# A change to a kernel

A Trainium2 kernel in raw Bass for eight cores. Each change is traced through the code before it is run; then its result is given, and at the end why.

## The inputs

From the reference program:

~~~python
kernel_name = 'mk_sandwich_d1_jaxref_1024_f8de48'
def setup_inputs(seed: int = 0):
    np.random.seed(seed)
    _w = jnp.asarray
    def _L0_attn_setup():
        import math
        import jax, jax.numpy as jnp
        import numpy as np
        NUM_HEAD = 16
        BLOCK_SIZE = 2048
        def get_slopes(n):
            def pow2(n):
                start = 2 ** (-2 ** (-(math.log2(n) - 3)))
                return [start * start ** i for i in range(n)]
            if math.log2(n).is_integer():
                return pow2(n)
            c = 2 ** math.floor(math.log2(n))
            return pow2(c) + get_slopes(2 * c)[0::2][:n - c]
        key = jax.random.key(seed)
        ks = jax.random.split(key, 5)
        B, T, C = (4, 2048, 1024)
        x = jax.random.normal(ks[0], (B, T, C), dtype=jnp.float32)
        Wq = 0.02 * jax.random.normal(ks[1], (C, C), dtype=jnp.float32)
        Wk = 0.02 * jax.random.normal(ks[2], (C, C), dtype=jnp.float32)
        Wv = 0.02 * jax.random.normal(ks[3], (C, C), dtype=jnp.float32)
        Wo = 0.02 * jax.random.normal(ks[4], (C, C), dtype=jnp.float32)
        return {'x': x, 'Wq': Wq, 'Wk': Wk, 'Wv': Wv, 'Wo': Wo}
    _L0_attn_in = _L0_attn_setup()
    def _L0_ffn_setup():
        import jax, jax.numpy as jnp
        import numpy as np
        E = 8
        TOP_K = 2
        LN_EPS = 1e-05
        def _layernorm(x, g, b):
            mu = jnp.mean(x, axis=-1, keepdims=True)
            var = jnp.var(x, axis=-1, keepdims=True)
            return (x - mu) * jax.lax.rsqrt(var + LN_EPS) * g + b
        key = jax.random.key(seed)
        ks = jax.random.split(key, 4)
        B, T, H, HF = (4, 2048, 1024, 2048)
        s_in = 1.0 / np.sqrt(H)
        s_hid = 1.0 / np.sqrt(HF)
        return {'x': jax.random.normal(ks[0], (B, T, H), dtype=jnp.float32), 'ln_g': jnp.ones((H,), dtype=jnp.float32), 'ln_b': jnp.zeros((H,), dtype=jnp.float32), 'rW': jax.random.normal(ks[1], (H, E), dtype=jnp.float32) * s_in, 'rb': jnp.zeros((E,), dtype=jnp.float32), 'W1': jax.random.normal(ks[2], (E, H, HF), dtype=jnp.float32) * s_in, 'b1': jnp.zeros((E, HF), dtype=jnp.float32), 'W2': jax.random.normal(ks[3], (E, HF, H), dtype=jnp.float32) * s_hid, 'b2': jnp.zeros((E, H), dtype=jnp.float32)}
    _L0_ffn_in = _L0_ffn_setup()
    _d = {
        "L0_attn_x": _L0_attn_in["x"],
        "L0_attn_Wq": _L0_attn_in["Wq"],
        "L0_attn_Wk": _L0_attn_in["Wk"],
        "L0_attn_Wv": _L0_attn_in["Wv"],
        "L0_attn_Wo": _L0_attn_in["Wo"],
        "L0_ffn_ln_g": _L0_ffn_in["ln_g"],
        "L0_ffn_ln_b": _L0_ffn_in["ln_b"],
        "L0_ffn_rW": _L0_ffn_in["rW"],
        "L0_ffn_rb": _L0_ffn_in["rb"],
        "L0_ffn_W1": _L0_ffn_in["W1"],
        "L0_ffn_b1": _L0_ffn_in["b1"],
        "L0_ffn_W2": _L0_ffn_in["W2"],
        "L0_ffn_b2": _L0_ffn_in["b2"],
    }
    _x0 = _d["L0_attn_x"]
    _d["L0_attn_x"] = jax.random.normal(jax.random.fold_in(jax.random.key(seed), 1), (8, 2048, 1024), dtype=_x0.dtype)
    del _x0
    return _d
~~~

## The kernel

This version passes the check below. Parts that the changes do not touch are left out, as marked.

~~~python
import math
import contextlib
import numpy as np
import concourse.bass as bass
import concourse.mybir as mybir
from concourse.bass_utils import run_bass_kernel_spmd
F32 = mybir.dt.float32
BF16 = mybir.dt.bfloat16
U8 = mybir.dt.uint8
I32 = mybir.dt.int32
U32 = mybir.dt.uint32
AF = mybir.ActivationFunctionType
# ... lines 13 to 15 left out
NH = 16
HD = 64
E = 8
HF = 2048
EPS = 1e-5
# ... lines 21 to 27 stand in the diff
    m = {}
    col = 0
    for h in range(NH):
        qw = QW[h]
        for qb in range(T // qw):
            qe = qb * qw + qw - 1
            for kb in range(qe // 128 + 1):
                m[(h, qb, kb)] = col
                col += 1
# ... lines 37 to 58 stand in the diff
AR_OB = 155648
# ... lines 60 to 66 stand in the diff
        return [start * start ** i for i in range(m)]
    if math.log2(n).is_integer():
        return pow2(n)
    c = 2 ** math.floor(math.log2(n))
    return pow2(c) + _slopes(2 * c)[0::2][:n - c]
def build_core_program(T=2048):
    assert T == BLK
    TC = T // 128
    QC = T // 512
    NB = 23
    NCH = 4
    NTAB = E * NCH * 128
    FAR = 1 << 20
    ZROW = 520
    SLOTS = E * BLK
    nc = bass.Bass("TRN2", target_bir_lowering=False)
    x_in = nc.dram_tensor("x", [T, C], F32, kind="ExternalInput").ap()
    Wq = nc.dram_tensor("Wq", [C, C], F32, kind="ExternalInput").ap()
    Wk = nc.dram_tensor("Wk", [C, C], F32, kind="ExternalInput").ap()
    Wv = nc.dram_tensor("Wv", [C, C], F32, kind="ExternalInput").ap()
    Wo = nc.dram_tensor("Wo", [C, C], F32, kind="ExternalInput").ap()
    W1 = nc.dram_tensor("W1", [E, C, HF], F32, kind="ExternalInput").ap()
    W2 = nc.dram_tensor("W2", [E, HF, C], F32, kind="ExternalInput").ap()
    b2v = nc.dram_tensor("b2", [E, C], F32, kind="ExternalInput").ap()
    rWv = nc.dram_tensor("rW", [C, E], F32, kind="ExternalInput").ap()
    lgb = nc.dram_tensor("lgb", [128, 2 * CCH], F32, kind="ExternalInput").ap()
    b1r = nc.dram_tensor("b1r", [128, FCH * E], F32, kind="ExternalInput").ap()
    rbc = nc.dram_tensor("rbc", [128, E], F32, kind="ExternalInput").ap()
    amap, acols = _acol_map(T)
    alibi_in = nc.dram_tensor("alibi", [128, acols], F32, kind="ExternalInput").ap()
    nmask_in = nc.dram_tensor("nmask", [128, 128], BF16, kind="ExternalInput").ap()
    ident_in = nc.dram_tensor("ident", [128, 128], BF16, kind="ExternalInput").ap()
    tri_in = nc.dram_tensor("tri", [128, 256], BF16, kind="ExternalInput").ap()
    rtab_in = nc.dram_tensor("rtab", [128, RT_COLS], F32, kind="ExternalInput").ap()
# ... lines 101 to 107 stand in the diff
    w1rows = W1.rearrange("e c f -> (e c) f")
    w2d = nc.dram_tensor("w2d", [NTAB, 4096], BF16, kind="Internal").ap()
    steps = [(c, pi, kb) for c in range(QC) for pi in range(NH // 2) for kb in range(4 * c + 4)]
    S = len(steps)
    pair_end = {}
    for i, (c, pi, kb) in enumerate(steps):
        if kb == 4 * c + 3:
            pair_end[i] = c * 8 + pi
    NPAIR = QC * 8
    T_HID = 12
# ... lines 118 to 125 stand in the diff
        if n < 72:
            return (n - 40) // 8 % 3, 2, n % 8
        return (n - 72) // 8, 3, n % 8
    def half_slot(k):
        if k < 40:
            return k
        if k < 48:
# ... lines 133 to 141 stand in the diff
            n_kv += 1
            ev_no.append(n_kv)
    es = contextlib.ExitStack()
    with es:
        arena = es.enter_context(nc.sbuf_tensor("arena", [128, AR_TOTAL], U8))
        ar_base = nc.lookup_mloc(arena).addr
        def vt(name, shape, dtype, byte_off):
            return nc.alloc_sbuf_tensor_at(name, shape, dtype, offset=ar_base + byte_off)
        qT = [vt("qT%d" % i, [128, CCH * 512], BF16, AR_Q + i * 8192) for i in range(2)]
        kv_off = [AR_KV, AR_KV + KV_STEP, AR_KV + 2 * KV_STEP, AR_WP]
        kT = [vt("kT%d" % i, [128, CCH * 512], BF16, kv_off[i]) for i in range(QC)]
        vg = [vt("vg%d" % i, [128, 32 * RW], BF16, kv_off[i] + 8192) for i in range(QC)]
        lbr_s = vt("lbr_s", [128, CCH * 128], F32, kv_off[2])
        wp = [vt("wp%d" % i, [128, 4096], BF16, AR_WP + i * 8192) for i in range(6)]
        zTc = [vt("zTc%d" % i, [128, CCH * 512], BF16, off)
               for i, off in enumerate((AR_AT, AR_AT + 8192, AR_H, AR_X1))]
        xpp = vt("xpp", [128, 4096], F32, AR_XPP)
        z1pp = vt("z1pp", [128, 3072], BF16, AR_Z1)
# ... lines 160 to 167 stand in the diff
        zTl = vt("zTl", [128, 4 * C], BF16, AR_ZTL)
        zrow = vt("zrow", [128, 2 * ZROW], I32, AR_ZROW)
        zrowl = vt("zrowl", [128, 4 * ZROW], I32, AR_ZRL)
        hid = [vt("hid%d" % i, [128, FCH * 256], BF16, AR_HID + i * 8192) for i in range(2)]
# ... lines 172 to 177 stand in the diff
        accT = [vt("accT%d" % i, [128, 4 * C], F32, AR_RING + i * 16384) for i in range(4)]
        x1T = [vt("x1T%d" % i, [128, 4 * C], F32, AR_RING + 65536 + i * 16384) for i in range(4)]
        lgb_s = es.enter_context(nc.sbuf_tensor("lgb_s", [128, 2 * CCH], F32))
        rbc_s = es.enter_context(nc.sbuf_tensor("rbc_s", [128, E], F32))
        ident_s = es.enter_context(nc.sbuf_tensor("ident_s", [128, 128], BF16))
        tri_s = es.enter_context(nc.sbuf_tensor("tri_s", [128, 256], BF16))
        rtab_s = es.enter_context(nc.sbuf_tensor("rtab_s", [128, RT_COLS], F32))
        idtab_s = es.enter_context(nc.sbuf_tensor("idtab_s", [128, 17], I32))
        rW_s = es.enter_context(nc.sbuf_tensor("rW_s", [128, CCH * E], F32))
        rWg_s = es.enter_context(nc.sbuf_tensor("rWg_s", [128, CCH * E], BF16))
        b2_s = es.enter_context(nc.sbuf_tensor("b2_s", [8, C], BF16))
# ... lines 189 to 199 stand in the diff
        lgS = es.enter_context(nc.sbuf_tensor("lgS", [128, 4 * 64], F32))
        mskS = es.enter_context(nc.sbuf_tensor("mskS", [128, TC * 16], BF16))
# ... lines 202 to 214 stand in the diff
        PBT = [ps[:, i * 512:(i + 1) * 512].bitcast(BF16) for i in range(8)]
# ... lines 216 to 222 stand in the diff
        s_z3out, s_z3in = sem("s_z3_store"), sem("s_z3_load")
        s_x1st = [sem("s_x1_store0"), sem("s_x1_store1")]
        s_accst = [sem("s_acc_store0"), sem("s_acc_store1")]
        s_pc = [sem("s_precast%d" % i) for i in range(4)]
        s_zi, s_zs = sem("s_zero_rows"), [sem("s_zscatter%d" % i) for i in range(6)]
        s_zg = [sem("s_zg0"), sem("s_zg1")]
        s_b1 = sem("s_b1_of_block")
        s_first = [sem("s_first%d" % i) for i in range(8)]
        s_ring = [sem("s_ring%d" % i) for i in range(16)]
        s_sca = [sem("s_scatter0"), sem("s_scatter1")]
        s_accl = [sem("s_acc_load%d" % i) for i in range(8)]
        s_x1l = [sem("s_x1_load%d" % i) for i in range(4)]
        s_y = sem("s_y_store")
        s_init, s_st0, s_rs0, s_z0 = sem("s_init"), sem("s_st0"), sem("s_rs0"), sem("s_z0")
# ... lines 237 to 245 stand in the diff
        s_mask, s_wd, s_rank, s_slot = sem("s_mask8"), sem("s_wdense"), sem("s_rank"), sem("s_slot")
        s_wT, s_wTc, s_b2, s_d8, s_cnt = sem("s_wT"), sem("s_wTc"), sem("s_b2mix"), sem("s_acc0"), sem("s_count")
        s_rb, s_rbr, s_rwg, s_zin = sem("s_rbias"), sem("s_rbias_done"), sem("s_rwg"), sem("s_zero_init")
        s_tab, s_tz, s_zTev, s_meta = sem("s_tables"), sem("s_tz"), sem("s_zTev"), sem("s_meta")
        s_h, s_gelu, s_w2r, s_o, s_ev = sem("s_h"), sem("s_gelu"), sem("s_w2_read"), sem("s_o"), sem("s_evict")
        s_fst, s_frs, s_ftmp, s_fout = sem("s_fst"), sem("s_frs"), sem("s_ftmp"), sem("s_fout")
        block = es.enter_context(nc.Block())
        def pair_rows(dram, tc, lo, hi):
            return dram[tc * 128:(tc + 2) * 128, lo:hi].rearrange("(two p) c -> p two c", p=128)
        def two(tile, lo):
            return tile[:, lo:lo + 2048].rearrange("p (two q) -> p two q", two=2)
# ... lines 257 to 266 left out
        def st(t, lo, hi):
            return st3[:, t * 40 + lo:t * 40 + hi]
        def zrow_slot(t):
            if t < T_HID:
# ... lines 271 to 286 stand in the diff
            for p in range(2, TC // 2):
                e.wait_ge(s_z0, 2 * p - 2)
                if p >= 4:
# ... lines 290 to 292 left out
            e.wait_ge(s_zin, 1)
            e.dma_start(out=zsd[SLOTS:SLOTS + 128, :], in_=zrow_slot(1)).then_inc(s_zi, 16)
# ... lines 295 to 297 left out
            def x0_in(t):
                i, k = tile_sem(t)
                if t < 2:
                    e.wait_ge(s_z3out, 16)
# ... lines 302 to 327 stand in the diff
                    e.wait_ge(s_x1st[t % 2], 16 * (t // 2))
                e.dma_start(out=x1d[t * 128:(t + 1) * 128, :], in_=x1_slot(t)).then_inc(s_x1st[t % 2], 16)
            def acc_out(t):
                e.wait_ge(s_d8, t + 1)
                if t >= 2:
                    e.wait_ge(s_accst[t % 2], 16 * (t // 2))
                e.dma_start(out=accd[t * 128:(t + 1) * 128, :], in_=x1_slot(t)).then_inc(s_accst[t % 2], 16)
# ... lines 335 to 345 stand in the diff
                    e.dma_start(out=zTc[2][:, :], in_=zt3d[:, :]).then_inc(s_z3in, 16)
                if i == 200:
                    e.wait_ge(s_mm, 96)
                    for t in range(T_HID, TC):
                        x0_in(t)
                for t in range(T_HID):
                    if i == it_at[t] + 9:
                        x1_out(t)
                    if i == it_at[t] + 24:
                        acc_out(t)
                    if 2 <= t and i == it_at[t - 2] + 28:
                        x0_in(t)
            for i in range(4, 8):
                e.wait_ge(s_pv, 2 * S)
# ... lines 360 to 382 left out
        def precast(e, n):
# ... lines 384 to 386 left out
            dst = chunk_view(w2d, n).rearrange("p (fc h) -> p fc h", fc=4)
            src = W2[e_, j * 512:(j + 1) * 512, :].rearrange("(fc p) h -> p fc h", p=128)
            e.dma_start(out=dst, in_=src).then_inc(s_pc[n % 4], 16)
# ... lines 390 to 423 left out
        def pool_program(e):
# ... lines 425 to 430 left out
            e.dma_start(out=rW_s[:, :].rearrange("p (cc e) -> p cc e", cc=CCH),
                        in_=rWv.rearrange("(cc p) e -> p cc e", p=128)).then_inc(s_small, 16)
            e.dma_start(out=b2_s[:, :], in_=b2v[:, :]).then_inc(s_small, 16)
# ... lines 434 to 438 left out
            def zscatter(t):
# ... lines 440 to 442 left out
                for k in range(2):
                    e.indirect_dma_start(
                        out=zsd[:, :],
                        out_offset=bass.IndirectOffsetOnAxis(ap=slotI[:, 2 * t + k:2 * t + k + 1], axis=0),
                        in_=zrow_slot(t), in_offset=None).then_inc(s_zs[i], 16)
# ... lines 448 to 452 left out
            for i in range(N_SLOT):
# ... lines 454 to 457 left out
                if i == S + 2:
                    e.wait_ge(s_pv, 2 * S)
# ... lines 460 to 471 left out
            for i in range(4):
                e.wait_ge(s_pc[i], 16 * E)
            e.wait_ge(s_tab, 1)
            gather_z(e, 0)
            e.wait_ge(s_pv, 2 * S)
# ... lines 477 to 480 left out
            for i in range(2):
                e.wait_ge(s_x1st[i], 16 * (TC // 2))
                e.wait_ge(s_accst[i], 16 * (TC // 2))
            for i in range(4, 8):
                gather_w2(e, 1, i, last_row2)
            for b in range(NB):
                if b >= 1:
                    scatter_o(e, b - 1, 1)
                if b + 2 < NB:
                    gather_z(e, b + 2)
                    e.wait_ge(s_h, FCH * (b + 1))
# ... lines 492 to 494 left out
                if b + 2 < NB:
                    for i in range(4, 8):
                        if i < 7:
                            e.wait_ge(s_w2r, 3 * b + i - 3)
                        else:
                            e.wait_ge(s_o, 2 * b + 2)
# ... lines 501 to 507 stand in the diff
                if tc >= 2:
                    e.wait_ge(s_ev0, tc - 1)
                for cc in range(CCH):
                    ins = e.transpose(PT[tc % 2][:, cc * 128:(cc + 1) * 128],
                                      z1[:, cc * 128:(cc + 1) * 128], ident_s[:, :])
# ... lines 513 to 515 left out
            e.wait_ge(s_small, 32)
            e.wait_ge(s_rwg, 1)
            for cc in range(CCH):
                ins = e.matmul(PB[4][:, 0:E], lbr_s[:, cc * 128:(cc + 1) * 128],
                               rW_s[:, cc * E:(cc + 1) * E], start=(cc == 0), stop=(cc == CCH - 1))
            ins.then_inc(s_rb, 1)
            def proj_mm(n, cc, bank):
                kind, c, r = group(n)
                zt = zTc[min(c, 2)]
                if kind < 2:
                    lw = wp[2 * kind + r // 4][:, cc * 512 + (r % 4) * 128:cc * 512 + (r % 4) * 128 + 128]
# ... lines 527 to 530 left out
                return e.matmul(PB[bank], lw, mv, start=(cc == 0), stop=(cc == CCH - 1))
            for n in range(48):
                kind, c, r = group(n)
                if kind == 0 and r == 0:
# ... lines 535 to 537 left out
                if c == 0 and r % 4 == 0:
                    e.wait_ge(s_w[2 * kind + r // 4], 16)
                if n >= 6:
                    wait_evict(e, n - 6)
                for cc in range(CCH):
# ... lines 543 to 546 left out
                if n >= 16 and n % 4 == 2:
                    transpose0(8 + (n - 16) // 4)
# ... lines 549 to 554 stand in the diff
                n = 48 + k // 2
                if k % 2 == 0:
                    if n >= 50:
                        wait_evict(e, n - 2 if n < 68 else n - 1)
                    if n >= 68:
                        e.wait_ge(s_x1, 1 + max(t for t in range(T_HID) if it_at[t] < i))
                    if n == 72:
                        e.wait_ge(s_z3in, 16)
                for cc in range(4 * (k % 2), 4 * (k % 2) + 4):
                    ins = proj_mm(n, cc, half_bank(n))
                if k % 2 == 1:
                    ins.then_inc(s_mm, 1)
            def scores(i):
                c, pi, kb = steps[i]
                lo = max(0, kb - 4 * c) * 128
                for h in range(2):
# ... lines 571 to 574 left out
                    kc = pi * 512 + kb % 4 * 128
                    ins = e.matmul(PB[2 * (i % 2) + h][:, lo:512],
                                   kT[kb // 4][r0:r0 + 64, kc:kc + 128],
                                   qT[c % 2][r0:r0 + 64, pi * 512 + lo:pi * 512 + 512],
                                   start=True, stop=(kb < 4 * c), tile_position=tile)
                    if kb < 4 * c:
                        ins.then_inc(s_sc, 1)
                if kb >= 4 * c:
                    for h in range(2):
                        e.matmul(PB[2 * (i % 2) + h][:, lo:lo + 128], ident_s[:, :], nmask_s[:, :],
                                 start=False, stop=True).then_inc(s_sc, 1)
            def weighted(i):
                c, pi, kb = steps[i]
                g = c * 8 + pi
                lo = max(0, kb - 4 * c) * 128
                for h in range(2):
                    e.wait_ge(s_ex, 2 * i + h + 1)
# ... lines 592 to 600 stand in the diff
                    if t == 0:
# ... lines 602 to 608 stand in the diff
                        e.wait_ge(s_d8, T_HID)
                    if t < T_HID:
                        for n in range(66, 96):
                            if n in (66, 67) or half_slot(2 * (n - 48) + 1) < it_at[t]:
                                last = n
                        if t == 0:
                            wait_evict(e, 66)
                        wait_evict(e, last)
                b = bank_of(t)
                for cc in range(2 * q, 2 * q + 2):
                    lw = TrAttn[(t // 4) % 2][:, cc * 512 + (t % 4) * 128:cc * 512 + (t % 4) * 128 + 128]
                    for cs in range(2):
                        ins = e.matmul(PB[b + cs], lw, wo[cs][:, cc * 512:cc * 512 + 512],
                                       start=(cc == 0), stop=(cc == CCH - 1))
                if q == 3:
                    ins.then_inc(s_wo, 1)
            def turn(t):
                e.wait_ge(s_x1, t + 1)
                e.wait_ge(s_zp, t + 1)
                for cc in range(CCH):
                    ins = e.transpose(PBT[bank_of(t)][:, cc * 128:(cc + 1) * 128],
                                      zrow_slot(t)[:, cc * 64:(cc + 1) * 64].bitcast(BF16), ident_s[:, :])
                ins.then_inc(s_tr3, 1)
            def logits(t):
                e.wait_ge(s_zTr, t + 1)
                for cc in range(CCH):
                    ins = e.matmul(PB[bank_of(t)][:, 0:E], zTr_slot(t)[:, cc * 128:(cc + 1) * 128],
                                   rWg_s[:, cc * E:(cc + 1) * E],
                                   start=(cc == 0), stop=(cc == CCH - 1))
                ins.then_inc(s_lg, 1)
            def rank(t):
                b = bank_of(t)
                e.wait_ge(s_wd, t + 1)
                e.matmul(PB[b][:, 0:8], tri_s[:, 0:128], mskS[:, t * 16:t * 16 + 8],
                         start=True, stop=False)
                e.matmul(PB[b][:, 0:8], tri_s[:, 128:256], macS[:, t * 8:t * 8 + 8],
                         start=False, stop=True)
                e.transpose(PBT[b][0:8, 512:640], mskS[:, t * 16 + 8:t * 16 + 16],
                            ident_s[:, :]).then_inc(s_rank, 1)
            def b2_mix(t):
                e.wait_ge(s_slot, t + 1)
                if t < T_HID:
                    for n in range(66, 96):
                        if n in (66, 67) or half_slot(2 * (n - 48) + 1) < it_at[t] + 22:
                            last = n
                    wait_evict(e, last)
                for hs in range(2):
                    ins = e.matmul(PB[bank_of(t) + hs], wT_s[0:8, :], b2_s[0:8, hs * 512:(hs + 1) * 512],
                                   start=True, stop=True)
                ins.then_inc(s_b2, 1)
# ... lines 659 to 665 stand in the diff
                        out_proj(t, i - it_at[t])
                    if i == it_at[t] + 14:
                        turn(t)
                    if i == it_at[t] + 16:
                        logits(t)
                    if i == it_at[t] + 20:
                        rank(t)
                    if i == it_at[t] + 22:
# ... lines 674 to 704 left out
            for b in range(NB):
# ... lines 706 to 725 left out
                e.wait_ge(s_gelu, FCH * (b + 1))
                for h in range(2):
                    if b > 0:
                        e.wait_ge(s_ev, 2 * (b - 1) + h + 1)
                    for fc in range(FCH):
# ... lines 731 to 736 left out
                        for hs in range(2):
                            o = (fc % 4) * 1024 + hs * 512
                            ins = e.matmul(PB[2 * h + hs], hid[b % 2][:, fc * 256 + h * 128:fc * 256 + h * 128 + 128],
                                           ring[slot][:, o:o + 512],
                                           start=(fc == 0), stop=(fc == FCH - 1))
# ... lines 742 to 744 left out
        def rsqrt_rows(e, st):
            e.activation(st[:, 14:15], st[:, 13:14], AF.Ln, bias=epsv[:, 0:1], scale=1.0)
            e.drain()
# ... lines 748 to 761 stand in the diff
                evict_q(n, n % 6)
                if n in (1, 3):
# ... lines 764 to 769 stand in the diff
                for h in range(2):
                    e.wait_ge(s_sc, 2 * i + h + 1)
                    if i >= 4:
                        e.wait_ge(s_pv, 2 * (i - 4) + h + 1)
                    qw = QW[2 * pi + h]
                    for a in range(lo // qw * qw, 512, qw):
                        a0 = max(lo, a)
                        ac = amap[(2 * pi + h, (c * 512 + a) // qw, kb)]
                        ins = e.activation(slab[i % 4][:, h * 512 + a0:h * 512 + a + qw],
                                           PB[2 * (i % 2) + h][:, a0:a + qw], AF.Exp,
                                           bias=alibi_s[:, ac:ac + 1], scale=0.125)
# ... lines 781 to 800 left out
            def turned(t):
                e.wait_ge(s_tr3, t + 1)
                e.copy(zTr_slot(t), PBT[bank_of(t)][:, :]).then_inc(s_zTr, 1)
            for i in range(N_SLOT):
                if i < S:
                    exps(i)
                for t in range(T_HID):
                    if i == it_at[t] + 6:
                        rstd1(t)
                    if i == it_at[t] + 10:
                        rstd2(t)
                    if i == it_at[t] + 12:
                        rstd3(t)
                    if i == it_at[t] + 18:
# ... lines 815 to 821 stand in the diff
                    rstd1(k)
                if T_HID <= k - 1 < TC:
                    rstd2(k - 1)
# ... lines 825 to 830 left out
            for b in range(NB):
# ... lines 832 to 834 left out
                for fc in range(FCH):
                    e.wait_ge(s_h, FCH * b + fc + 1)
                    e.activation(hid[b % 2][:, fc * 256:(fc + 1) * 256], PB[4 + fc % 2][:, 0:256], AF.Gelu,
# ... lines 838 to 857 left out
        def tables(e):
# ... lines 859 to 903 left out
            e.tensor_scalar(zidx[:, :], tb[:, 520:520 + 2 * NB], rtab_s[:, 113:114], None, ALU.add)
            e.tensor_scalar(v3, ebS[:, :], 7.0, None, ALU.min)
            e.drain()
            e.tensor_tensor(ehot[:, :].rearrange("p (b e) -> p b e", e=8), bc(tb, 616, 616 + NB, 8),
# ... lines 908 to 912 left out
            v4 = tb[:, 664:664 + NB]
            e.tensor_scalar(same, same, float(FAR), None, ALU.mult)
            e.drain()
            e.scalar_tensor_tensor(v4, v3, float(C), same, ALU.mult, ALU.add)
            e.scalar_tensor_tensor(v3, v3, float(NCH * 128), same, ALU.mult, ALU.add)
            e.drain()
            e.tensor_tensor(widx1[:, :].rearrange("p (b j) -> p b j", j=CCH), bc(tb, 664, 664 + NB, CCH),
                            bc_mid(rtab_s, 120, 120 + CCH, NB), ALU.add)
            e.tensor_tensor(widx[:, :].rearrange("p (b j) -> p b j", j=NCH), bc(tb, 616, 616 + NB, NCH),
                            bc_mid(rtab_s, 114, 114 + NCH, NB), ALU.add)
            return e.drain()
# ... lines 924 to 937 stand in the diff
                e.wait_ge(s_x[(tc // 2) % 2], 16 * (tc // 4 + 1))
                row_stats(e, xb, sp).then_inc(s_st0, 1)
# ... lines 940 to 944 left out
            def evac0(tc):
                e.wait_ge(s_tr0, tc + 1)
                dst = zTc[tc // 4][:, :].rearrange(
                    "p (cc t) -> p cc t", cc=CCH)[:, :, (tc % 4) * 128:(tc % 4) * 128 + 128]
                e.tensor_copy(dst, PT[tc % 2][:, 0:1024].rearrange(
                    "p (cc q) -> p cc q", cc=CCH)).then_inc(s_ev0, 1)
# ... lines 951 to 953 left out
            norm0(2)
            evac0(1)
# ... lines 956 to 961 stand in the diff
            e.tensor_copy(lbr_s[:, :].rearrange("p (cc q) -> p cc q", q=128), bc(lgb_s, CCH, 2 * CCH, 128))
            e.drain().then_inc(s_rwg, 1)
            e.wait_ge(s_rb, 1)
            e.tensor_add(rbc_s[:, :], rbc_s[:, :], PB[4][:, 0:E])
            e.drain().then_inc(s_rbr, 1)
            def evict_kv(n, bank):
                kind, c, r = group(n)
                e.wait_ge(s_mm, n + 1)
                if kind == 1:
# ... lines 971 to 981 stand in the diff
            norm0(6)
            evac0(4)
# ... lines 984 to 987 left out
            for n in range(16, 48):
                evict_kv(n, n % 6)
                if n % 4 == 0:
                    norm0(8 + (n - 16) // 4)
                if n % 4 == 3:
# ... lines 993 to 1019 stand in the diff
                e.bn_stats(st(t, 0, 6), PB[b])
                e.bn_stats(st(t, 6, 12), PB[b + 1])
# ... lines 1022 to 1115 left out
            for i in range(N_SLOT):
                if i in evict_at:
                    evict(evict_at[i])
                if i in recip_at:
                    recip(recip_at[i])
                if i in norm_at:
                    normalise(norm_at[i])
                for t in range(T_HID):
                    if i == it_at[t] + 4:
                        d1(t)
                    if i == it_at[t] + 8:
                        d2(t)
                    if i == it_at[t] + 11:
                        d4(t)
                    if i == it_at[t] + 13:
                        d6(t)
                    if i == it_at[t] + 15:
                        d3(t)
                    if i == it_at[t] + 17:
                        d5(t)
                    if i == it_at[t] + 19:
                        d7(t)
                    if i == it_at[t] + 21:
                        slots(t)
                    if i == it_at[t] + 23:
# ... lines 1141 to 1151 stand in the diff
                if T_HID <= k - 1 < TC:
                    d2(k - 1)
# ... lines 1154 to 1160 left out
                    d7(k - 3)
                if T_HID <= k - 4 < TC:
                    slots(k - 4)
# ... lines 1164 to 1169 stand in the diff
                e.wait_ge(s_tz, b + 1)
                if b >= 2:
                    e.wait_ge(s_h, FCH * (b - 1))
                for cc in range(CCH):
                    e.tensor_scalar(zT[b % 2][:, cc * 256:(cc + 1) * 256],
                                    PT[cc // 4][:, (cc % 4) * 256:(cc % 4) * 256 + 256],
                                    lgb_s[:, cc:cc + 1], lgb_s[:, CCH + cc:CCH + cc + 1],
                                    ALU.mult, ALU.add)
                e.drain().then_inc(s_zTev, 1)
                e.tensor_tensor(b1x[:, :].rearrange("p (f e) -> p f e", e=E),
                                b1_s[:, :].rearrange("p (f e) -> p f e", e=E),
                                bc_mid(ehot, b * E, (b + 1) * E, FCH), ALU.mult)
# ... lines 1182 to 1184 left out
                e.tensor_reduce(b1g[b % 2][:, :], b1x[:, :].rearrange("p (f e) -> p f e", e=E),
                                AX, ALU.add).then_inc(s_b1, 1)
                zf = zg[b % 2][:, :].rearrange("p (h r) -> p h r", h=2)[:, :, 512:517].bitcast(F32)
                w1_, w2_ = wv[:, 4 * b:4 * b + 2], wv[:, 4 * b + 2:4 * b + 4]
                e.scalar_tensor_tensor(w1_, zf[:, :, 1:2].squeeze(2), ebS[:, b:b + 1], zf[:, :, 3:4].squeeze(2),
# ... lines 1190 to 1242 left out
    for (h, qb, kb), col in amap.items():
# ... lines 1244 to 1277 left out
def kernel(L0_attn_x, L0_attn_Wq, L0_attn_Wk, L0_attn_Wv, L0_attn_Wo,
           L0_ffn_ln_g, L0_ffn_ln_b, L0_ffn_rW, L0_ffn_rb, L0_ffn_W1,
           L0_ffn_b1, L0_ffn_W2, L0_ffn_b2):
    T = 2048
# ... lines 1282 to 1285 left out
    lgb = np.ascontiguousarray(np.concatenate([lg, lb], axis=1))
    b1rr = np.ascontiguousarray(
        np.asarray(L0_ffn_b1, np.float32).reshape(E, FCH, 128).transpose(2, 1, 0).reshape(128, FCH * E))
    rbc = np.ascontiguousarray(np.broadcast_to(np.asarray(L0_ffn_rb, np.float32), (128, E)))
# ... lines 1290 to 1307 left out
~~~

## The check

Each version is built for the chip and then run in the instruction-level simulator with its race detector on. The run must end, and the outputs must be finite and agree with the reference within bounds. A version can fail by a data race, a semaphore race, a deadlock, NaN or inf, wrong values, a read of memory that it has not written, or a refusal by the build. The simulator fills memory that was never written with NaN and refuses most reads of bytes that still belong to an earlier tile.

## Change 1, to the kernel above

~~~diff
--- before.py
+++ after.py
@@ -21,7 +21,7 @@
 BLK = 2048
 CCH = C // 128
 FCH = HF // 128
-RW = 130
+RW = 192
 RT_COLS = 128
 QW = [128, 128, 256, 256] + [512] * 12
 def _acol_map(T):
@@ -37,22 +37,21 @@
     return m, col
 AR_Q = 0
 AR_KV = 16384
-KV_STEP = 16512
-AR_WP = 65920
-AR_H = 115072
-AR_P = 123264
-AR_AT = 131456
-AR_WO = 147840
-AR_STG = 164224
-AR_BCR = 176512
-AR_X1 = 180608
-AR_ZTR = 188800
-AR_ZROW = 190848
+KV_STEP = 20480
+AR_WP = 77824
+AR_H = 126976
+AR_P = 135168
+AR_AT = 143360
+AR_WO = 159744
+AR_STG = 176128
+AR_X1 = 184320
+AR_ZTR = 192512
+AR_ZROW = 194560
 AR_XPP = AR_WO
 AR_Z1 = AR_STG
 AR_X1L = AR_WP + 32768
 AR_ZTL = AR_H
-AR_ZRL = AR_STG
+AR_ZRL = AR_WP + 20480
 AR_RING = 0
 AR_HID = 131072
 AR_ZT = 147456
@@ -60,7 +59,8 @@
 AR_ZG = 163840
 AR_TB = 172544
 AR_STF = 176640
-AR_TOTAL = 195008
+AR_TAB = AR_X1
+AR_TOTAL = 198720
 def _slopes(n):
     def pow2(m):
         start = 2 ** (-(2 ** (-(math.log2(m) - 3))))
@@ -101,7 +101,6 @@
     idtab_in = nc.dram_tensor("idtab", [128, 17], I32, kind="ExternalInput").ap()
     y_out = nc.dram_tensor("y", [T, C], F32, kind="ExternalOutput").ap()
     zt3d = nc.dram_tensor("zt3d", [128, CCH * 512], BF16, kind="Internal").ap()
-    recd = nc.dram_tensor("recd", [QC * 8, 1024], F32, kind="Internal").ap()
     x1d = nc.dram_tensor("x1d", [T, C], F32, kind="Internal").ap()
     accd = nc.dram_tensor("accd", [T + 128, C], F32, kind="Internal").ap()
     zsd = nc.dram_tensor("zsd", [SLOTS + 128, ZROW], I32, kind="Internal").ap()
@@ -118,8 +117,8 @@
     it_at = [46 + 24 * t for t in range(T_HID)]
     N_SLOT = it_at[-1] + 26
     evict_at = {i + 2: g for i, g in pair_end.items()}
-    recip_at = {i + 7: g for i, g in pair_end.items()}
-    norm_at = {i + 13: g for i, g in pair_end.items()}
+    recip_at = {i + 3: g for i, g in pair_end.items()}
+    norm_at = {i + 5: g for i, g in pair_end.items()}
     def group(n):
         if n < 48:
             return n // 16, n % 16 // 8, n % 8
@@ -133,9 +132,11 @@
             return 56 + k - 40
         return 104 + 24 * ((k - 48) // 12) + (k - 48) % 12
     half_at = {half_slot(k): k for k in range(96)}
+    def by_act(n):
+        return group(n)[0] == 0 or 48 <= n < 68
     ev_no, n_q, n_kv = [], 0, 0
     for n in range(96):
-        if group(n)[0] == 0:
+        if by_act(n):
             n_q += 1
             ev_no.append(n_q)
         else:
@@ -160,8 +161,8 @@
         slab = [vt("slab%d" % i, [128, 1024], BF16, AR_P + i * 2048) for i in range(4)]
         TrAttn = [vt("TrAttn%d" % i, [128, CCH * 512], BF16, AR_AT + i * 8192) for i in range(2)]
         wo = [vt("wo%d" % i, [128, 4096], BF16, AR_WO + i * 8192) for i in range(2)]
-        stg = [vt("stg%d" % i, [128, 1024], F32, AR_STG + i * 4096) for i in range(3)]
-        bcR = [vt("bcR%d" % i, [128, 512], F32, AR_BCR + i * 2048) for i in range(2)]
+        num = [vt("num%d" % i, [128, 512], F32, AR_STG + i * 4096) for i in range(2)]
+        den = [vt("den%d" % i, [128, 512], F32, AR_STG + i * 4096 + 2048) for i in range(2)]
         x1_t = vt("x1t", [128, 2 * C], F32, AR_X1)
         x1_l = vt("x1l", [128, 4 * C], F32, AR_X1L)
         zTr = vt("zTr", [128, C], BF16, AR_ZTR)
@@ -172,6 +173,15 @@
         zT = [vt("zT%d" % i, [128, CCH * 256], BF16, AR_ZT + i * 4096) for i in range(2)]
         ob = [vt("ob%d" % i, [128, C], F32, AR_OB + i * 4096) for i in range(2)]
         zg = [vt("zg%d" % i, [128, 2 * ZROW], I32, AR_ZG + i * 8 * ZROW) for i in range(2)]
+        ebS = vt("ebS", [128, NB], F32, AR_TAB + 0)
+        zidx = vt("zidx", [128, 2 * NB], I32, AR_TAB + 96)
+        widx1 = vt("widx1", [128, CCH * NB], I32, AR_TAB + 288)
+        widx = vt("widx", [128, NCH * NB], I32, AR_TAB + 1024)
+        tokI = vt("tokI", [128, 2 * NB], I32, AR_TAB + 1408)
+        wv = vt("wv", [128, 4 * NB], F32, AR_TAB + 1600)
+        wsum = vt("wsum", [128, 2 * NB], F32, AR_TAB + 1984)
+        b1x = vt("b1x", [128, FCH * E], F32, AR_TAB + 2176)
+        ehot = vt("ehot", [128, NB * E], F32, AR_TAB + 2688)
         tb = vt("tb", [128, 1024], F32, AR_TB)
         stF = vt("stF", [128, TC * 24], F32, AR_STF)
         ring = [vt("ring%d" % i, [128, 4096], BF16, AR_RING + i * 8192) for i in range(16)]
@@ -189,11 +199,7 @@
         wT_s = es.enter_context(nc.sbuf_tensor("wT_s", [8, 128], BF16))
         alibi_s = es.enter_context(nc.sbuf_tensor("alibi_s", [128, acols], F32))
         nmask_s = es.enter_context(nc.sbuf_tensor("nmask_s", [128, 128], BF16))
-        rcin = [es.enter_context(nc.sbuf_tensor("rcin%d" % i, [128, 8], F32)) for i in range(2)]
-        rcout = [es.enter_context(nc.sbuf_tensor("rcout%d" % i, [128, 8], F32)) for i in range(2)]
         b1_s = es.enter_context(nc.sbuf_tensor("b1_s", [128, FCH * E], F32))
-        b1x = es.enter_context(nc.sbuf_tensor("b1x", [128, FCH * E], F32))
-        ehot = es.enter_context(nc.sbuf_tensor("ehot", [128, NB * E], F32))
         b1g = [es.enter_context(nc.sbuf_tensor("b1g%d" % i, [128, FCH], F32)) for i in range(2)]
         stP = es.enter_context(nc.sbuf_tensor("stP", [128, 128], F32))
         st3 = es.enter_context(nc.sbuf_tensor("st3", [128, TC * 40], F32))
@@ -202,13 +208,6 @@
         macS = es.enter_context(nc.sbuf_tensor("macS", [128, (TC + 1) * 8], BF16))
         slotF = es.enter_context(nc.sbuf_tensor("slotF", [128, TC * 2], F32))
         slotI = es.enter_context(nc.sbuf_tensor("slotI", [128, TC * 2], I32))
-        ebS = es.enter_context(nc.sbuf_tensor("ebS", [128, NB], F32))
-        zidx = es.enter_context(nc.sbuf_tensor("zidx", [128, 2 * NB], I32))
-        widx1 = es.enter_context(nc.sbuf_tensor("widx1", [128, CCH * NB], I32))
-        widx = es.enter_context(nc.sbuf_tensor("widx", [128, NCH * NB], I32))
-        tokI = es.enter_context(nc.sbuf_tensor("tokI", [128, 2 * NB], I32))
-        wv = es.enter_context(nc.sbuf_tensor("wv", [128, 4 * NB], F32))
-        wsum = es.enter_context(nc.sbuf_tensor("wsum", [128, 2 * NB], F32))
         epsv = es.enter_context(nc.sbuf_tensor("epsv", [128, 1], F32))
         ps = es.enter_context(nc.psum_tensor("ps", [128, 8 * 512], F32))
         PB = [ps[:, i * 512:(i + 1) * 512] for i in range(8)]
@@ -216,7 +215,7 @@
         PT = [PBT[6], PBT[7]]
         def sem(name):
             return es.enter_context(nc.semaphore(name))
-        s_const, s_small = sem("s_const"), sem("s_small")
+        s_const, s_small, s_id = sem("s_const"), sem("s_small"), sem("s_ident")
         s_x = [sem("s_xa_load"), sem("s_xb_load")]
         s_w = [sem("s_w%d" % i) for i in range(8)]
         s_x0 = [sem("s_x0_load%d" % i) for i in range(6)]
@@ -237,9 +236,7 @@
         s_tr0, s_ev0 = sem("s_tr0"), sem("s_ev0")
         s_mm, s_evq, s_evk = sem("s_proj"), sem("s_evict_q"), sem("s_evict_kv")
         s_sc, s_ex, s_pv, s_stg = sem("s_score"), sem("s_exp"), sem("s_pv"), sem("s_stage")
-        s_dl = [sem("s_den_move0"), sem("s_den_move1")]
-        s_rcp, s_ml = sem("s_recip"), sem("s_attn")
-        s_rs, s_bcl = [sem("s_rec_store0"), sem("s_rec_store1")], [sem("s_rec_bcast0"), sem("s_rec_bcast1")]
+        s_ml = sem("s_attn")
         s_wo, s_e1, s_st1, s_a1, s_x1, s_st2 = sem("s_wo"), sem("s_wo_evict"), sem("s_st1"), sem("s_rstd1"), sem("s_x1"), sem("s_st2")
         s_a2, s_d3, s_a3, s_d3b, s_zp = sem("s_rstd2"), sem("s_var3"), sem("s_rstd3"), sem("s_zscale"), sem("s_zp")
         s_tr3, s_zTr, s_lg, s_d5, s_a5 = sem("s_tr3"), sem("s_zTr"), sem("s_logit"), sem("s_top2"), sem("s_exp2")
@@ -271,16 +268,22 @@
                 return zrow[:, (t % 2) * ZROW:(t % 2) * ZROW + ZROW]
             return zrowl[:, (t - T_HID) * ZROW:(t - T_HID + 1) * ZROW]
         def wait_evict(e, n):
-            e.wait_ge(s_evq if group(n)[0] == 0 else s_evk, ev_no[n])
+            e.wait_ge(s_evq if by_act(n) else s_evk, ev_no[n])
+        def v_of(c, r):
+            o = (r % 4 * 8 + r // 4 * 4) * RW
+            return vg[c][:, o:o + 4 * RW].rearrange("p (j h d) -> p j h d", h=3, d=64)[:, :, 0:3:2, :]
+        def v_ones(c):
+            return vg[c][:, :].rearrange("p (n r) -> p n r", r=RW)[:, :, 64:128]
         def chunk_view(dram, n):
             return dram[n * 128:(n + 1) * 128, :]
         def ring_of(b, i):
             return (b * 8 + i) % 16
         def sp_program(e):
+            e.dma_start(out=ident_s[:, :], in_=ident_in[:, :]).then_inc(s_id, 16)
             for p in range(2):
                 e.dma_start(out=two(xpp, (p % 2) * 2048),
                             in_=pair_rows(x_in, 2 * p, 0, C)).then_inc(s_x[p % 2], 16)
-            for dst, src in ((ident_s, ident_in), (lgb_s, lgb), (rbc_s, rbc), (alibi_s, alibi_in),
+            for dst, src in ((lgb_s, lgb), (rbc_s, rbc), (alibi_s, alibi_in),
                              (nmask_s, nmask_in), (tri_s, tri_in), (b1_s, b1r), (rtab_s, rtab_in),
                              (idtab_s, idtab_in)):
                 e.dma_start(out=dst[:, :], in_=src[:, :]).then_inc(s_const, 16)
@@ -302,26 +305,6 @@
                 elif t < T_HID:
                     e.wait_ge(s_accst[t % 2], 16 * (t // 2))
                 e.dma_start(out=x1_slot(t), in_=x_in[t * 128:(t + 1) * 128, :]).then_inc(s_x0[i], 16)
-            def den_move(g):
-                e.wait_ge(s_stg, 2 * g + 2)
-                if g >= 2:
-                    e.wait_ge(s_rcp, g - 1)
-                e.dma_start(out=rcin[g % 2][0:64, :], in_=stg[g % 3][64:65, 0:512].rearrange(
-                    "o (p q) -> o p q", q=8)).then_inc(s_dl[g % 2], 16)
-                e.dma_start(out=rcin[g % 2][64:128, :], in_=stg[g % 3][63:64, 512:1024].rearrange(
-                    "o (p q) -> o p q", q=8)).then_inc(s_dl[g % 2], 16)
-            def rec_out(g):
-                e.wait_ge(s_rcp, g + 1)
-                e.dma_start(out=recd[g:g + 1, :].rearrange("o (p q) -> (o p) q", q=8),
-                            in_=rcout[g % 2][:, :]).then_inc(s_rs[g % 2], 16)
-            def rec_in(g):
-                e.wait_ge(s_rs[g % 2], 16 * (g // 2 + 1))
-                if g >= 2:
-                    e.wait_ge(s_ml, 2 * (g - 1))
-                for h in range(2):
-                    e.dma_start(out=bcR[g % 2][h * 64:h * 64 + 64, :],
-                                in_=recd[g:g + 1, h * 512:h * 512 + 512].to_broadcast([64, 512])
-                                ).then_inc(s_bcl[g % 2], 16)
             def x1_out(t):
                 e.wait_ge(s_x1, t + 1)
                 if t >= 2:
@@ -335,11 +318,6 @@
             x0_in(0)
             x0_in(1)
             for i in range(N_SLOT):
-                if i in evict_at:
-                    den_move(evict_at[i])
-                if i in recip_at:
-                    rec_out(recip_at[i])
-                    rec_in(recip_at[i])
                 if i == 66:
                     e.wait_ge(s_z3out, 16)
                     e.wait_ge(s_mm, 72)
@@ -501,7 +479,7 @@
                         gather_w2(e, b + 2, i, last_row2)
             scatter_o(e, NB - 1, 1)
         def pe_program(e):
-            e.wait_ge(s_const, 16 * 9)
+            e.wait_ge(s_id, 16)
             def transpose0(tc):
                 z1 = z1pp[:, (tc % 3) * 1024:(tc % 3) * 1024 + 1024]
                 e.wait_ge(s_z0, tc + 1)
@@ -549,6 +527,7 @@
             e.wait_ge(s_evq, ev_no[15])
             e.wait_ge(s_evk, ev_no[47])
             e.wait_ge(s_ev0, TC)
+            e.wait_ge(s_const, 16 * 8)
             def half_bank(n):
                 return 6 + n % 2 if n < 68 else 7
             def proj_half(k, i):
@@ -592,9 +571,7 @@
                     if kb == 0 and g >= 1:
                         e.wait_ge(s_stg, 2 * (g - 1) + h + 1)
                     v0 = (kb % 4 * 8 + pi) * RW
-                    stat = vg[kb // 4][:, v0:v0 + 65] if h == 0 else vg[kb // 4][:, v0 + 1:v0 + 129]
-                    mtop = 65 if h == 0 else 128
-                    e.matmul(PB[4 + h][0:mtop, lo:512], stat, slab[i % 4][:, h * 512 + lo:h * 512 + 512],
+                    e.matmul(PB[4 + h][:, lo:512], vg[kb // 4][:, v0 + 64 * h:v0 + 64 * h + 128], slab[i % 4][:, h * 512 + lo:h * 512 + 512],
                              start=(kb == 0), stop=(kb == 4 * c + 3)).then_inc(s_pv, 1)
             def out_proj(t, q):
                 if q == 0:
@@ -602,7 +579,7 @@
                         e.wait_ge(s_w[6], 16)
                         e.wait_ge(s_w[7], 16)
                     if t % 4 == 0:
-                        e.wait_ge(s_ml, 16 * (t // 4 + 1))
+                        e.wait_ge(s_ml, 8 * (t // 4 + 1))
                     if 1 <= t <= T_HID - 1:
                         e.wait_ge(s_d8, t)
                     if t == TC - 1:
@@ -659,7 +636,9 @@
             for i in range(N_SLOT):
                 if i < S:
                     scores(i)
-                if 2 <= i < S + 2:
+                if 2 <= i < S + 2 and steps[i - 2][2] > 0:
+                    if steps[i - 2][2] == 1:
+                        weighted(i - 3)
                     weighted(i - 2)
                 for t in range(T_HID):
                     if it_at[t] <= i < it_at[t] + 4:
@@ -748,14 +727,18 @@
             return e.activation(st[:, 15:16], st[:, 14:15], AF.Exp, bias=0.0, scale=-0.5)
         def act_program(e):
             e.wait_ge(s_init, 1)
-            e.wait_ge(s_const, 16 * 9)
             def rstd0(tc):
                 e.wait_ge(s_st0, tc + 1)
                 rsqrt_rows(e, stP[:, (tc % 2) * 64:(tc % 2) * 64 + 18]).then_inc(s_rs0, 1)
             def evict_q(n, bank):
                 kind, c, r = group(n)
                 e.wait_ge(s_mm, n + 1)
-                e.copy(qT[c % 2][:, r * 512:(r + 1) * 512], PB[bank]).then_inc(s_evq, 1)
+                if kind == 2:
+                    e.copy(v_of(c, r), PB[bank].rearrange(
+                        "p (j h d) -> p j h d", h=2, d=64)).then_inc(s_evq, 1)
+                else:
+                    dst = qT[c % 2] if kind == 0 else kT[c]
+                    e.copy(dst[:, r * 512:(r + 1) * 512], PB[bank]).then_inc(s_evq, 1)
             for tc in range(6):
                 rstd0(tc)
             for n in range(16):
@@ -764,6 +747,7 @@
                     rstd0(6 + n // 2)
             for tc in range(8, TC):
                 rstd0(tc)
+            e.wait_ge(s_const, 16 * 8)
             def exps(i):
                 c, pi, kb = steps[i]
                 lo = max(0, kb - 4 * c) * 128
@@ -815,7 +799,7 @@
                         exp_top2(t)
                 if i in half_at and half_at[i] % 2 == 1:
                     n = 48 + half_at[i] // 2
-                    if group(n)[0] == 0:
+                    if by_act(n):
                         evict_q(n, 6 + n % 2 if n < 68 else 7)
             for k in range(T_HID, TC + 3):
                 if k < TC:
@@ -924,14 +908,10 @@
         def dve_program(e):
             e.memset(epsv[:, :], EPS)
             for c in range(QC - 1):
-                e.memset(vg[c][:, :].rearrange("p (n r) -> p n r", r=RW)[:, :, 64:65], 1.0)
+                e.memset(v_ones(c), 1.0)
             e.memset(macS[:, 0:8], 0.0)
             e.memset(zrow[:, :].bitcast(F32), 0.0)
             e.drain().then_inc(s_init, 1)
-            e.wait_ge(s_const, 16 * 9)
-            e.memset(zrow_slot(1)[:, 513:515].bitcast(F32), -1.0)
-            e.tensor_copy(zrow_slot(1)[:, 512:513], idtab_s[:, 16:17])
-            e.drain().then_inc(s_zin, 1)
             def norm0(tc):
                 xb = xpp[:, (tc % 4) * 1024:(tc % 4) * 1024 + 1024]
                 sp = stP[:, (tc % 2) * 64:(tc % 2) * 64 + 18]
@@ -956,6 +936,10 @@
             norm0(3)
             evac0(2)
             evac0(3)
+            e.wait_ge(s_const, 16 * 8)
+            e.memset(zrow_slot(1)[:, 513:515].bitcast(F32), -1.0)
+            e.tensor_copy(zrow_slot(1)[:, 512:513], idtab_s[:, 16:17])
+            e.drain().then_inc(s_zin, 1)
             e.wait_ge(s_small, 32)
             e.tensor_tensor(rWg_s[:, :].rearrange("p (cc e) -> p cc e", e=E),
                             rW_s[:, :].rearrange("p (cc e) -> p cc e", e=E), bc(lgb_s, 0, CCH, E), ALU.mult)
@@ -971,11 +955,9 @@
                     e.tensor_copy(kT[c][:, r * 512:(r + 1) * 512], PB[bank]).then_inc(s_evk, 1)
                 else:
                     if c == QC - 1 and r == 0:
-                        e.memset(vg[c][:, :].rearrange("p (n r) -> p n r", r=RW)[:, :, 64:65], 1.0)
+                        e.memset(v_ones(c), 1.0)
                         e.drain()
-                    o = (r % 4 * 8 + r // 4 * 4) * RW
-                    v4 = vg[c][:, o:o + 4 * RW].rearrange("p (j h d) -> p j h d", h=2, d=65)
-                    e.tensor_copy(v4[:, :, :, 0:64], PB[bank].rearrange(
+                    e.tensor_copy(v_of(c, r), PB[bank].rearrange(
                         "p (j h d) -> p j h d", h=2, d=64)).then_inc(s_evk, 1)
             norm0(4)
             norm0(5)
@@ -993,27 +975,22 @@
                     evac0(8 + (n - 16) // 4)
             def evict(g):
                 i = max(k for k in pair_end if pair_end[k] == g)
-                if g >= 3:
-                    e.wait_ge(s_ml, 2 * (g - 2))
                 e.wait_ge(s_pv, 2 * i + 1)
-                e.tensor_copy(stg[g % 3][0:65, 0:512], PB[4][0:65, :]).then_inc(s_stg, 1)
+                e.tensor_copy(num[g % 2][0:64, :], PB[4][0:64, :])
+                e.tensor_copy(den[g % 2][0:64, :], PB[4][64:128, :]).then_inc(s_stg, 1)
                 e.wait_ge(s_pv, 2 * i + 2)
-                e.tensor_copy(stg[g % 3][:, 512:1024], PB[5]).then_inc(s_stg, 1)
+                e.tensor_copy(num[g % 2][64:128, :], PB[5][64:128, :])
+                e.tensor_copy(den[g % 2][64:128, :], PB[5][0:64, :]).then_inc(s_stg, 1)
             def recip(g):
-                e.wait_ge(s_dl[g % 2], 32 * (g // 2 + 1))
-                if g >= 2:
-                    e.wait_ge(s_rs[g % 2], 16 * (g // 2))
-                e.reciprocal(rcout[g % 2][:, :], rcin[g % 2][:, :]).then_inc(s_rcp, 1)
+                e.drain()
+                e.reciprocal(den[g % 2][:, :], den[g % 2][:, :])
             def normalise(g):
-                e.wait_ge(s_bcl[g % 2], 32 * (g // 2 + 1))
                 c, pi = g // 8, g % 8
                 if c >= 2 and pi == 0:
                     e.wait_ge(s_wo, 4 * (c - 1))
                 e.drain()
-                for h in range(2):
-                    e.tensor_mul(TrAttn[c % 2][h * 64:h * 64 + 64, pi * 512:(pi + 1) * 512],
-                                 stg[g % 3][h * 64:h * 64 + 64, h * 512:h * 512 + 512],
-                                 bcR[g % 2][h * 64:h * 64 + 64, :]).then_inc(s_ml, 1)
+                e.tensor_mul(TrAttn[c % 2][:, pi * 512:(pi + 1) * 512], num[g % 2][:, :],
+                             den[g % 2][:, :]).then_inc(s_ml, 1)
             def d1(t):
                 b = bank_of(t)
                 e.wait_ge(s_wo, t + 1)
@@ -1141,11 +1118,8 @@
                         d8(t)
                 if i in half_at and half_at[i] % 2 == 1:
                     n = 48 + half_at[i] // 2
-                    if group(n)[0] > 0:
+                    if not by_act(n):
                         evict_kv(n, 6 + n % 2 if n < 68 else 7)
-            for g in range(NPAIR):
-                if g not in [norm_at[i] for i in norm_at if i < N_SLOT]:
-                    normalise(g)
             for k in range(T_HID, TC + 6):
                 if k < TC:
                     d1(k)
@@ -1164,6 +1138,7 @@
                 if T_HID <= k - 5 < TC - 1:
                     d8(k - 5)
             e.wait_ge(s_cnt, 1)
+            e.wait_ge(s_accst[0], 16 * (T_HID // 2))
             tables(e).then_inc(s_tab, 1)
             d8(TC - 1)
             def affine(b):
~~~

### Trace

1. Hunks, in order.
   - `RW` 130→192: stride of `vg`.
   - Arena offsets move. `bcR` is dropped, `AR_ZRL` goes to `AR_WP + 20480`, and `AR_TAB = AR_X1` is new.
   - `recd` goes.
   - `recip_at` +7→+3, `norm_at` +13→+5.
   - `by_act` gives n 48..67 to ScalarE.
   - `stg` becomes `num`/`den`. The tables move into the arena at `AR_TAB`.
   - Semaphores: `s_id` is new; `s_dl`, `s_rcp`, `s_rs`, `s_bcl` go.
   - Helpers `v_of` and `v_ones`. `ident_s` gets its own DMA, so `s_const` counts 8.
   - SP loses `den_move`, `rec_out`, `rec_in`.
   - PE: full-width `weighted`, `s_ml` target 8, and the kb=0 step delayed one slot.
   - ScalarE: `evict_q` takes kinds 1 and 2; its `s_const` wait moves later.
   - VectorE: `s_zin` block moved; new `evict`, `recip`, `normalise`; tail loop of `normalise` removed; `s_accst[0]` wait before `tables`.

2. Layout. `vg` is 32·192·2 = 12288 B, plus `kT` 8192 B, so 20480 = `KV_STEP`. 16384+3·20480 = 77824 = `AR_WP`, and six 8192 B `wp` tiles end at 126976 = `AR_H`. `vg[3]` ends at 98304, where `zrowl` starts (8320 B, to 106624), below `x1_l` at 110592. `zrow` ends at 198720 = `AR_TOTAL`.

3. Total SBUF, after the change. Arena 198720; the listed small tensors (with `alibi_s` at 896 columns = 3584 B, `st3` 2560, `b2_s` 2048) come to about 13752, giving 212472 B. The Trainium skill gives about 208 KiB usable per partition (212992 B). The sum fits by a few hundred bytes. The removed tensors give back about 3.5 KB against 3712 B of arena growth, so the old total was nearly the same.

4. V layout. A pair's 192 columns are V0 | ones | V1. `v_of` picks h = 0 and 2 of 3; `v_ones` fills 64:128. For h=0, columns 0:128 give numerators in rows 0:64 of `PB[4]` and sums in 64:128; for h=1, columns 64:192 give the reverse in `PB[5]`. `evict` copies match those rows, and `den` is filled on all 128 rows. Both inputs of the `tensor_mul` start at partition 0.

5. Does `vg[3]` overwrite live weights? It covers `wp[1]` and half of `wp[2]`. Its first write, in `evict_kv(88)`, follows `e.wait_ge(s_mm, n + 1)` = 89, after all Q and K products of chunk 3.

6. Constants. `s_const` now has eight DMAs and the printed waits ask `16 * 8`. The early transposes need only `ident_s`, behind `s_id`. Pool's lines 425 to 430 are left out, so any `s_const` wait there is unseen.

7. Tables at `AR_X1` occupy 3424 B of `x1_t` slot 0. The last user is `acc_out(10)`, the sixth increment of `s_accst[0]`, and the wait is 16·6 = 96. `acc_out(12)` itself waits for 96 before issuing, so no other increment fills in.

8. Eviction counts. `ev_no` is recomputed with `by_act`, and `wait_evict` follows it. n=48..63 on ScalarE write `kT[2]` and `vg[2]`; PE's `wait_evict(e, n - 2 ...)` now uses one monotone count, `s_evq`.

9. Delayed `weighted`. For a pair ending at step j, `weighted(j)` runs at slot j+2, `evict` at VectorE slot j+2, and the next pair's kb=0 product at PE slot j+4, behind `s_stg`. `exps(i)` needs `weighted(i-4)`, issued no later than PE slot i-1. The short pairs of c=0 (4 steps) close: evict 5, recip 6, normalise 8, next evict 9. `num[g % 2]` is reused only after its own normalise on the same engine.

10. `s_ml` counts one per pair, so out_proj(0) wants 8: pair 7 ends at step 31, normalise slot 36, before slot 46. The largest normalise slot is 319+5 = 324 < `N_SLOT` = 46+264+26 = 336, so the removed tail loop had nothing left to do.

11. `normalise` keeps `if c >= 2 and pi == 0: e.wait_ge(s_wo, 4 * (c - 1))`. Does its earlier slot still let PE supply that count? Chunk 0 has 32 steps and chunk 1 has 64, so chunk 2 starts at step 96 and pair g=16 ends at 96+11 = 107. `norm_at` is now slot 112 (120 before). There VectorE waits for `s_wo` ≥ 4, which is the end of `out_proj(3)`.

12. `it_at` = 46, 70, 94, 118, so `out_proj(3)` runs at PE slots 118..121. Its q=0 does `e.wait_ge(s_d8, t)` with t=3, hence `d8(2)`, which VectorE runs at slot `it_at[2] + 23` = 117. VectorE is in order and stands at slot 112, so `d8(2)` is not reached.

13. PE stops even earlier: `rank(2)` at slot `it_at[2] + 20` = 114 waits `s_wd` ≥ 3. The printed VectorE steps for token tile 2 after slot 112 are `d5` (111), `d7` (113), `slots` (115), `d8` (117). The exact producer line of `s_wd` is left out, but even without that stop the wait on `s_d8` in step 12 closes the cycle.

14. Could another engine give the fourth `s_wo`? Only `ins.then_inc(s_wo, 1)` in `out_proj` at q=3 does, once per t, and PE reaches t=3 only in order at slot 121. Could `d8(2)` run elsewhere? Its tail call covers only t ≥ `T_HID`. So VectorE waits for PE and PE for VectorE.

15. Check on the old slot: at 120 VectorE had passed 117, so `s_d8` = 3 was available and PE could finish `out_proj(3)` at 121. This agrees with the passing version. The wait for chunk 3 is not reached.

16. Weighing. The cycle between `normalise(16)` and `out_proj(3)` holds on every schedule, because both queues are in program order and the slot numbers are fixed. No printed line before it shows an unordered access or illegal operand; the `num` copies from `PB[4]`/`PB[5]` carry no increment of their own but precede the signalling `den` copy on VectorE's strict FIFO queue. The run should stop part-way through chunk 2, with VectorE on `s_wo` and PE on a VectorE semaphore.

Verdict before the run: it deadlocks (chance of passing: 4 in 100).

### Result

The version deadlocked.

~~~text
DeadlockException: Deadlock detected!
simulate(): machine quiescent with 5 timeline(s) still parked — deadlock:
  Core 0: PE waits for DVE, DVE waits for PE.
  Core 0: PE is stuck at I-3333 (EventSemaphore, just before kernel.py:619): s_wdense (Sem209) is 2 and must be >= 3. DVE I-15428 (Drain, just before kernel.py:1077) would add 1, but comes 22 instructions after I-15406, where DVE is stuck; 13 more instructions would add to it.
  Core 0: DVE is stuck at I-15406 (EventSemaphore, just before kernel.py:992): s_wo (Sem192) is 3 and must be >= 4. PE I-3432 (Matmult, kernel.py:598) would add 1, but comes 99 instructions after I-3333, where PE is stuck; 12 more instructions would add to it.
  Core 0: ACT is stuck at I-12397 (EventSemaphore, just before kernel.py:762): s_score (Sem187) is 230 and must be >= 231. PE I-3344 (Matmult, kernel.py:555) would add 1, but comes 11 instructions after I-3333, where PE is stuck; 409 more instructions would add to it.
  Core 0: PL is stuck at I-402 (EventSemaphore, just before kernel.py:422): s_slot (Sem211) is 2 and must be >= 3. DVE I-15439 (Drain, just before kernel.py:1091) would add 1, but comes 33 instructions after I-15406, where DVE is stuck; 13 more instructions would add to it.
  Core 0: SP is stuck at I-184 (EventSemaphore, just before kernel.py:317): s_acc0 (Sem215) is 2 and must be >= 3. DVE I-15442 (TensorScalarPtr, kernel.py:1091) would add 1, but comes 36 instructions after I-15406, where DVE is stuck; 13 more instructions would add to it.
~~~

## Trying a fix

Steps 11 to 13 found it: DVE's `s_wo` is 3 and needs 4; PE's `s_wdense` is 2 and needs 3. `normalise(24)` at slot 212 repeats it: `out_proj(7)` needs `d8(6)`, slot 213. Only those two pairs get back their old offset; the `s_wo` wait must stay, guarding `TrAttn`.

~~~diff
--- before.py
+++ after.py
@@ -119,5 +119,5 @@
     evict_at = {i + 2: g for i, g in pair_end.items()}
     recip_at = {i + 3: g for i, g in pair_end.items()}
-    norm_at = {i + 5: g for i, g in pair_end.items()}
+    norm_at = {i + (13 if g in (16, 24) else 5): g for i, g in pair_end.items()}
     def group(n):
         if n < 48:
~~~

The two normalisations move to slots 120 and 220, after `d8(2)` at 117 and `d8(6)` at 213, so PE can finish `out_proj(3)` and `out_proj(7)`. `evict(18)` at 133 and `evict(26)` at 241 still follow, so `num` and `den` survive, and no dictionary key collides. The main risk is a fault hidden later: the tail's moved `zrowl`, the tables over `x1_t`, or left-out ring loads. Those ranges appear ordered, so passing is likely. Chance of passing: 83 in 100.

The patched version passed the check.

The run confirms the order on the simulator; the patched version was not run on a chip. The patch cures the fault and keeps the `s_wo` wait. It gives up the earlier normalisation for pairs 16 and 24 only. By the printed slots, offsets of 11 and 7 would also place them after `d8(2)` and `d8(6)`. The forecast's "Those ranges appear ordered" rests partly on left-out lines.

## Why change 1 failed

The deciding rule is that two in-order queues must not each wait for a later instruction of the other. It comes from the code and the message.

In the kernel before the change, `normalise` for the first pair of chunks 2 and 3 stood after the `d8` call on which the awaited `out_proj` depends, and that protected the same wait.

A chip would hang too: the Trainium skill's page on hangs lists unsatisfiable semaphore waits.

The trace in hindsight. The forecast of the deadlock was right, by the right cause, and steps 11 to 13 decided it. One detail is false: step 13 lists `d5` (slot 111) among the VectorE steps after slot 112, while only `d7` (113), `slots` (115) and `d8` (117) come after it. The verdict does not rest on that entry.

Step 13 named `s_wd` although its producer line is left out; the message confirms that VectorE raises it. Step 11 named only chunk 2's wait and step 15 left chunk 3's unexamined, though it had the same fault. Step 6 left Pool's possible `s_const` wait unseen, and step 7 relied on `x1_slot`, whose definition is left out.

The build accepts the layout, which step 3 put a few hundred bytes under the limit. The patched version changes nothing but `norm_at`, so its pass shows that the checker raises none of those doubts against the rest of the change. The run brought out no second fault.

To carry over. When a step that waits on another engine is moved earlier in a fixed slot schedule, recompute for every chunk the slot of the awaited instruction, and check that everything it needs from the waiting engine comes before the new slot.
